# A change to a kernel

A Trainium2 kernel in raw Bass. Each change is traced through the code before it is run; then its result is given, and at the end why.

## The inputs

From the reference program:

~~~python
kernel_name = 'mk_lm_tower_d1_tok_ids768_r4_78b94b'
~~~

The reference program's inputs, by name, type and shape:

~~~text
x: int32 [16, 128]
mask_BS_i1_0: int32 [16, 128]
L0_tok_word_emb: float32 [50257, 192]
L0_tok_pos_emb: float32 [512, 192]
L0_tok_type_emb: float32 [2, 192]
L0_tok_ln_gamma: float32 [192]
L0_tok_ln_beta: float32 [192]
L0_attn_w_qkv: float32 [576, 192]
L0_attn_w_proj: float32 [192, 192]
L0_attn_b_proj: float32 [192]
L0_ffn_Wsc: float32 [192, 4]
L0_ffn_bsc: float32 [4]
L0_ffn_W1c: float32 [4, 192, 768]
L0_ffn_b1c: float32 [4, 768]
L0_ffn_W2c: float32 [4, 768, 192]
L0_ffn_b2c: float32 [4, 192]
L0_ffn_Wsu: float32 [192, 4]
L0_ffn_bsu: float32 [4]
L0_ffn_W1u: float32 [4, 192, 768]
L0_ffn_b1u: float32 [4, 768]
L0_ffn_W2u: float32 [4, 768, 192]
L0_ffn_b2u: float32 [4, 192]
~~~

## The kernel

This version passes the check below. Parts that the changes do not touch are left out, as marked.

~~~python
from contextlib import ExitStack
import concourse.bass as bass
from concourse import mybir
F32 = mybir.dt.float32
F16 = mybir.dt.float16
BF16 = mybir.dt.bfloat16
I32 = mybir.dt.int32
ALU = mybir.AluOpType
ACT = mybir.ActivationFunctionType
AX = mybir.AxisListType.X
ds = bass.ds
P = 128
SEQS = 16
NT = SEQS
N = NT * P
D = 192
D2 = D - P
DX = 2 * P
# ... lines 19 to 21 left out
CH = HEADS // RG
QC = CH * P
F = 768
FC = F // P
E = 4
CAP = N // E
LAG = 6
TC = NT + E - 1
TU = (N - CAP) // P + E - 1
TT = TC + TU
EPS = 1e-5
XS = 2.0 ** 11
VS = 2.0 ** -3
UN = 1.0 / (XS * XS)
# ... lines 36 to 39 left out
LEVELS = 7
STEPS = 15
# ... lines 42 to 44 left out
def upto(engine, semaphore, count):
    if not isinstance(count, int) or count > 0:
        engine.wait_ge(semaphore, count)
def clip(count, most):
    return min(count, most) if isinstance(count, int) else count
# ... lines 50 to 56 stand in the diff
        def sem(name):
            return ctx.enter_context(nc.semaphore(name))
        ident = sb("ident", [P, P], F32)
        before = sb("before", [P, P], F16)
# ... lines 61 to 65 left out
        iota_s = sb("iota_s", [P, P], F32)
# ... lines 67 to 72 stand in the diff
        pos_sb = sb("pos_sb", [P, D], F32)
        ty = sb("ty", [P, 2, D], F32)
        gamma_sb = sb("gamma_sb", [P, D], F32)
# ... lines 76 to 82 stand in the diff
        w_hi = sb("w_hi", [P, AC], F16)
# ... lines 84 to 119 left out
        xn2 = sb("xn2", [P, 2, DX], F32)
        x2t = sb("x2t", [P, 2, P], F32)
        logits = sb("logits", [P, NT, 2 * E], F32)
        R2 = NT * 2
        top = sb("top", [P, R2], F32)
        lg = sb("lg", [P, R2, E], F32)
# ... lines 126 to 139 stand in the diff
        above = sb("above", [P, 2, NT, E * STEPS], F16)
# ... lines 141 to 144 left out
        n_over = sb("n_over", [P, E], F32)
# ... lines 146 to 167 stand in the diff
        oh_s = st[:, 0:N // 2].bitcast(F16).rearrange("p (t s) -> p t s", t=NT)
        at0 = N // 2 + 3 * F
        oh_t = st[:, at0:at0 + NT * TC].rearrange("p (i t) -> p i t", i=NT)
        oh_m = st[:, at0 + NT * TC:at0 + 2 * NT * TC].bitcast(F16).rearrange("p (i a t) -> p i a t", i=NT, a=2)
        inv = sb("inv", [P, 2, TC], F32)
        empty = sb("empty", [P, TC], F32)
        out_f = sb("out_f", [P, TC], F32)
        experts = sb("experts", [1, TT], I32)
        idx_in = sb("idx_in", [P, TT], I32)
# ... lines 177 to 179 left out
        bank = ctx.enter_context(nc.psum_tensor("bank", [P, 8, 512], F32))
        V_BANK, X2_BANK, T_BANK, Q_BANK = 4, 5, 6, 7
        s_ids, s_emb, s_small, s_wqkv, s_biases, s_b2 = sem("s_ids"), sem("s_emb"), sem("s_small"), sem("s_wqkv"), sem("s_biases"), sem("s_b2")
# ... lines 183 to 188 left out
        s_const, s_pconst, s_types, s_pt = sem("s_const"), sem("s_pconst"), sem("s_types"), sem("s_pt")
        s_bproj, s_add, s_e, s_zero = sem("s_bproj"), sem("s_add"), sem("s_e"), sem("s_zero")
# ... lines 191 to 194 left out
        s_mv = [sem(f"s_mv{n}") for n in range(3)]
# ... lines 196 to 202 stand in the diff
        s_max = [sem(f"s_max{r}") for r in range(RG)]
# ... lines 204 to 207 left out
        s_O, s_rd, s_att = sem("s_O"), sem("s_rd"), sem("s_att")
        s_xn2 = sem("s_xn2")
# ... lines 210 to 215 stand in the diff
        s_rkx, s_rank = sem("s_rkx"), sem("s_rank")
        s_w1 = sem("s_w1")
        s_XT, s_xhi, s_xlo = sem("s_XT"), sem("s_xhi"), sem("s_xlo")
# ... lines 219 to 225 stand in the diff
                body(i)
        at_step = {i: n for n, i in enumerate((-2, -1, 1, 3, 5, 7, 9, 11))}
        at_tile = {i: 2 * E + n for n, i in enumerate((8, 11, 12, 13, 14, 15, 16, 17))}
        def lookup(engine, found, first, n):
            got = nc.values_load_multi_w_load_instructions(
                experts[0:1, ds(first, n)], engines=[engine], min_val=0, max_val=2 * E - 1,
                skip_runtime_bounds_check_because="a count of E - 1 comparisons, plus 0 or E")[1]
            for m in range(n):
                found[first + m] = got[m]
        block = ctx.enter_context(nc.Block())
        @block.sync
        def _(sp):
            sp.dma_start(ids_sb[:, :], ids).then_inc(s_ids, 16)
            sp.dma_start(pos_sb[:, :], pos).then_inc(s_emb, 16)
            sp.dma_start(wide(ty[:, :, :]), type_emb.broadcast_to([P, 2 * D])).then_inc(s_emb, 16)
            sp.dma_start(types_sb[:, :], types).then_inc(s_emb, 16)
            sp.dma_start(bproj_sb[:, :], b_proj.broadcast_to([P, D])).then_inc(s_bproj, 16)
            sp.dma_start(gamma_sb[:, :], gamma.broadcast_to([P, D])).then_inc(s_small, 16)
            sp.dma_start(beta_sb[:, :], beta.broadcast_to([P, D])).then_inc(s_small, 16)
# ... lines 245 to 251 stand in the diff
                sp.dma_start(w1_f[:, x % 2, :], wexp[:, x * WE:x * WE + 2 * F]).then_inc(s_exp[x % 2], 16)
            def load_second(x):
                sp.dma_start(e_2[:, x, :], wexp[:, x * WE + 2 * F:(x + 1) * WE]).then_inc(s_exp2, 16)
            load_first(0)
            load_first(1)
            def body(i):
# ... lines 258 to 262 left out
                if within(n, NT):
                    sp.wait_ge(s_h2, n + 1)
                    upto(sp, s_out0, 16 * n)
                    sp.dma_start(out[ds(n * P, P), :], h2[:, n % 2, :]).then_inc(s_out0, 16)
# ... lines 267 to 277 left out
        def _(pool):
# ... lines 279 to 283 left out
            pool.affine_select(out=ident[:, :], in_=ident[:, :], compare_op=ALU.not_equal, fill=1.0,
                               base=0, pattern=[[-1, P]], channel_multiplier=1).then_inc(s_const, 1)
            pool.affine_select(out=before[:, :], in_=ones[:, :], compare_op=ALU.is_gt, fill=0.0,
                               base=0, pattern=[[1, P]], channel_multiplier=-1).then_inc(s_const, 1)
# ... lines 288 to 306 left out
            def first_norm(n):
                pool.wait_ge(s_rs, n + 2)
                upto(pool, s_T, n - 1)
                at = (n + 1) % 2
                for lo, to in ((0, 0), (P, D)):
                    pool.tensor_scalar(xn[:, n % 2, to:to + D - lo], h[:, n, lo:], mv[:, at, 1, 0:1], rstd[:, at, 1:2],
                                       ALU.subtract, ALU.mult).then_inc(s_xn, 1)
            def second_norm(n):
# ... lines 315 to 317 left out
                at = (n + LAG) % 2
                pool.tensor_scalar(xn2[:, n % 2, 0:D], h2[:, n % 2, :], mv[:, at, 2, 0:1], rstd[:, at, 2:3],
                                   ALU.subtract, ALU.mult).then_inc(s_xn2, 1)
            pool.wait_ge(s_ids, 16)
# ... lines 322 to 327 stand in the diff
                if within(i + 4, NT + LAG):
# ... lines 329 to 334 left out
                    second_norm(i - 2)
# ... lines 336 to 349 stand in the diff
                if g in (0, TC):
                    pool.wait_ge(s_route, 1 + (g == TC))
                upto(pool, s_XT, g - GB + 1)
                pool.indirect_dma_start(
                    out=xg[:, g % GB, :], out_offset=None, in_=xrows,
                    in_offset=bass.IndirectOffsetOnAxis(ap=idx_in[:, g:g + 1], axis=0)).then_inc(s_gather[g % GB], 16)
            def scatter(o):
                if o in (0, TC):
                    pool.wait_ge(s_route_out, 1 + (o == TC))
                if o == TC:
                    for n in range(YB):
                        pool.wait_ge(s_scatter[n], 16 * len(range(n, TC, YB)))
# ... lines 362 to 376 left out
        def _(act_e):
# ... lines 378 to 384 left out
            def piece_hi(n):
# ... lines 386 to 389 left out
                else:
                    upto(act_e, s_esplit, n - 1)
                    act_e.activation(masked[:, :], w1_f[:, x % 2, F:2 * F], ACT.Copy,
                                     scale=low_rows[:, :]).then_inc(s_ehi, 1)
            def queries(n):
                if within(n, NT):
                    act_e.wait_ge(s_Q, n + 1)
                    act_e.activation(q_sb[:, n % 2, :], bank[:, Q_BANK, 0:QC], ACT.Copy,
                                     scale=low_heads[:, :]).then_inc(s_q, 1)
# ... lines 399 to 406 left out
            def turned(n, r):
                if within(n, NT):
                    act_e.wait_ge(s_PT[r], n + 1)
                    upto(act_e, s_O, n)
                    act_e.activation(probs_t[:, r, :, :].rearrange("p c k -> p (c k)"),
                                     bank[:, r, 0:QC], ACT.Copy).then_inc(s_PTe[r], 1)
            def rows_hi(n):
                if within(n, NT + 3):
                    act_e.wait_ge(s_T, n + 1)
                    upto(act_e, s_VY, n)
                    lo, hi = (0 if within(n, NT) else DX), (2 * DX if within(n - 3, NT) else DX)
                    act_e.activation(t_hi[:, lo:hi], bank[:, T_BANK, lo:hi], ACT.Copy, scale=XS).then_inc(s_Thi, 1)
# ... lines 419 to 425 stand in the diff
                if within(n, NT):
                    act_e.wait_ge(s_O, n + 1)
                    upto(act_e, s_OB, n)
                    act_e.activation(o_t[:, :], bank[:, Q_BANK, 0:QC], ACT.Copy).then_inc(s_OT, 1)
# ... lines 430 to 432 left out
            def body(i):
# ... lines 434 to 443 left out
                halves_hi(i)
# ... lines 445 to 451 stand in the diff
            def expert_hi(t):
                act_e.wait_ge(s_XT, t + 1)
                upto(act_e, s_H[1], t - 1)
                act_e.activation(xg_hi[:, t % 2, :], bank[:, 4, 0:DX], ACT.Copy,
                                 scale=XS).then_inc(s_xhi, 1)
            found = {}
            act_e.wait_ge(s_route, 1)
            lookup(mybir.EngineType.Activation, found, 0, TC)
# ... lines 460 to 468 stand in the diff
                    piece_hi(at_tile[t])
                upto(act_e, s_Y, t - 1)
                for half in range(2):
                    act_e.wait_ge(s_H[half], t + 1)
                    for f in range(half * 3, half * 3 + 3):
                        ins = act_e.activation(
# ... lines 475 to 477 left out
                            scale=UN)
                    ins.then_inc(s_g[half], 1)
        @block.vector
        def _(dve):
            stt = dve.scalar_tensor_tensor
            dve.wait_ge(s_const, 5)
            dve.tensor_scalar(low_heads_i[:, :], low_heads_i[:, :], HD, None, ALU.bitwise_and).then_inc(s_r, 1)
            dve.wait_ge(s_r, 1)
            dve.memset(v_sb[:, :, :, HD:], 1.0).then_inc(s_v, 1)
            dve.wait_ge(s_v, 1)
# ... lines 488 to 494 stand in the diff
            dve.tensor_copy(types_f[:, :], types_sb[:, :]).then_inc(s_types, 1)
            dve.wait_ge(s_pt, 2)
            dve.wait_ge(s_types, 1)
            dve.wait_ge(s_zero, 3)
            def projection_bias():
                dve.wait_ge(s_bproj, 16)
                dve.memset(row_xs[:, :], XS).then_inc(s_bias, 1)
                dve.tensor_scalar(bias_f[:, 0, :], bproj_sb[:, :], VS / UN / XS, None, ALU.mult).then_inc(s_bias, 1)
# ... lines 503 to 505 left out
                dve.tensor_tensor(bias_f[:, 1, :], bias_f[:, 0, :], bias_h[:, 0, :], ALU.subtract).then_inc(s_bias, 1)
                dve.tensor_scalar(bias_m[:, 0, :], bias_h[:, 0, :], ident[:, 0:1], None, ALU.mult).then_inc(s_bias, 1)
# ... lines 508 to 581 left out
            def normalised(n):
                if within(n, NT):
                    dve.wait_ge(s_OB, n + 1)
                    o = bank[:, X2_BANK, 0:QC].rearrange("p (h e) -> p h e", h=HEADS)
                    dve.reciprocal(rden[:, :, :], o[:, :, HD:HD + 1]).then_inc(s_rd, 1)
                    dve.wait_ge(s_rd, n + 1)
                    upto(dve, s_T, n + 3)
                    for h0, at in ((0, 0), (P // HD, D)):
                        g = HEADS - h0
                        dve.tensor_tensor(att[:, at:at + g * HD].rearrange("p (h e) -> p h e", h=g),
                                          o[:, h0:HEADS, 0:HD], rden[:, h0:HEADS, :].broadcast_to([P, g, HD]),
                                          ALU.mult).then_inc(s_att, 1)
            def residual(n):
                if within(n, NT):
                    dve.wait_ge(s_VY, n + 4)
                    upto(dve, s_out0, 16 * (n - 1))
                    upto(dve, s_xn2, n - 1)
                    stt(out=h2[:, n % 2, :], in0=bank[:, V_BANK, D:2 * D], scalar=UN / VS,
# ... lines 600 to 608 stand in the diff
            def maxima(n, r):
                if within(n, NT):
                    dve.wait_ge(s_S[r], n + 1)
                    upto(dve, s_P[r], n)
                    dve.tensor_reduce(negmax[:, r, :], bank[:, r, 0:QC].rearrange("p (c k) -> p c k", c=CH),
                                      AX, ALU.max, negate=True).then_inc(s_max[r], 1)
# ... lines 615 to 618 left out
            def stats_of_h2(n):
# ... lines 620 to 627 stand in the diff
                normalised(i - 1)
# ... lines 629 to 648 left out
            def own(*written):
                for ins in written:
# ... lines 651 to 690 stand in the diff
                    dve.tensor_tensor(late[:, 1, :, :], under[:, :, :], oh_r[:, :, 0, :], ALU.mult))
                own(dve.tensor_tensor(late[:, 2, :, :], late[:, 0, :, :], late[:, 1, :, :], ALU.add))
# ... lines 693 to 750 stand in the diff
                if level > 0:
                    dve.wait_ge(s_cnt, level)
                    own(stt(out=passed[:, old, :, 0:STEPS],
# ... lines 754 to 756 left out
                if level < LEVELS:
# ... lines 758 to 760 left out
                    dve.tensor_tensor(above[:, now, :, :].rearrange("p i (e m) -> p i e m", e=E),
                                      keys[:, :, :].unsqueeze(3).broadcast_to([P, NT, E, STEPS]),
                                      cand[:, now, :, :].unsqueeze(1).broadcast_to([P, NT, E, STEPS]),
                                      ALU.is_ge).then_inc(s_above, 1)
# ... lines 765 to 775 left out
            def rows_lo(t):
                dve.wait_ge(s_xhi, t + 1)
                stt(out=xg_lo[:, t % 2, :], in0=bank[:, 4, 0:DX], scalar=XS,
                    in1=xg_hi[:, t % 2, :], op0=ALU.mult, op1=ALU.subtract).then_inc(s_xlo, 1)
            def rows_out(o):
# ... lines 781 to 784 left out
                dve.tensor_tensor(yb[:, :], bank[:, 5, 0:D], wide(b2_sb[:, ds(found[o], 1), :]), ALU.add).then_inc(s_yb, 1)
# ... lines 786 to 788 left out
                dve.tensor_scalar(y[:, o % YB, :], yb[:, :], slot_scale[:, o:o + 1], None, ALU.mult).then_inc(s_y, 1)
            dve.wait_ge(s_b2, 16)
            found = {}
            dve.wait_ge(s_route, 1)
            lookup(mybir.EngineType.DVE, found, 0, TC)
            copy_w1(0)
# ... lines 795 to 803 stand in the diff
                    rows_lo(t + 1)
# ... lines 805 to 807 left out
                if t <= LEVELS:
                    thresholds(t)
# ... lines 810 to 821 stand in the diff
            pe.wait_ge(s_const, 5)
            def transposed(b, at, rows):
                pe.transpose(bank[:, b, at:at + P], rows[:, 0:P], ident[:, :])
# ... lines 825 to 871 left out
            def attended_t(n, first):
                if within(n, NT):
# ... lines 874 to 876 left out
                    pe.wait_ge(s_att, 2 * (n + 1))
                    ins = transposed(T_BANK, DX, att[:, :])
                    if not first or n + 3 >= NT:
                        ins.then_inc(s_T, 1)
# ... lines 881 to 887 stand in the diff
            def weighted(n):
                if within(n, NT):
# ... lines 890 to 892 left out
                    pe.wait_ge(s_q, clip(n + 2, NT))
# ... lines 894 to 906 left out
            def queries_of(n):
                if within(n, NT):
                    upto(pe, s_OT, n - 1)
                    heads_of(0, Q_BANK, s_Q)
            def turned_back(n):
# ... lines 912 to 925 stand in the diff
                                   ((x0h, hi), (x0h, lo), (x0l, hi), (x1h, mix), (x1l, mix)))
                    if within(m - 3, NT):
# ... lines 928 to 930 left out
                        hi, lo, mix = parts(2 * QC + D, D)
                        to = bank[:, V_BANK, D:2 * D]
                        pe.matmul(to, row_xs[:, :], bias_rows[:, :], start=True, stop=False)
# ... lines 934 to 953 stand in the diff
                keys_of(i + 1)
# ... lines 955 to 959 left out
            def counts(of, done):
                at = bank[:, 7, 0:(NT + 1) * E]
# ... lines 962 to 966 left out
                ins = pe.matmul(at, ones[:, :], of[:, NT:, :].broadcast_to([P, NT + 1, E]), start=False, stop=True)
                ins.then_inc(done, 1)
# ... lines 969 to 974 stand in the diff
                ins.then_inc(s_inv, 1)
            pe.wait_ge(s_ohx, 1)
            counts(ohx, s_pre)
# ... lines 978 to 980 left out
            pe.wait_ge(s_route, 1)
# ... lines 982 to 986 left out
            found = {}
            lookup(mybir.EngineType.PE, found, 0, TC)
# ... lines 989 to 997 stand in the diff
                    pe.wait_ge(s_above, t)
                    for n in range(NT):
                        ins = pe.matmul(bank[:, 6, 0:E * STEPS], ones[:, :], above[:, (t - 1) % 2, n, :],
                                        start=(n == 0), stop=(n == NT - 1))
                    ins.then_inc(s_cnt, 1)
                if t == LEVELS + 1:
                    pe.wait_ge(s_rkx, 1)
                    counts(rkx, s_rank)
# ... lines 1006 to 1012 stand in the diff
                    x0l, x1l = xg_lo[:, par, 0:P], xg_lo[:, par, P:DX]
# ... lines 1014 to 1022 left out
                if 0 <= t - 1:
# ... lines 1024 to 1026 left out
                    to = bank[:, 5, 0:D]
                    for c in range(FC):
                        ins = pe.matmul(to, act[:, 1 - par, c * P:(c + 1) * P],
# ... lines 1030 to 1037 stand in the diff
    from concourse import mybir as mb
    from concourse.bass_utils import run_bass_kernel_spmd as run
    a = {k: np.asarray(v) for k, v in inputs.items()}
    laid = {}
# ... lines 1042 to 1049 left out
    def halves(w):
        return np.stack([w[:P], np.concatenate([w[P:], w[P:]])])
    w = a["L0_attn_w_qkv"].T
    twice = [np.repeat(w[:, n * D:(n + 1) * D].reshape(D, HEADS, 1, HD), 2, axis=2).reshape(D, QC)
# ... lines 1054 to 1061 stand in the diff
        np.concatenate([*halves(w1[e]), w2[e].reshape(FC, P, D).transpose(1, 0, 2).reshape(P, FC * D)], axis=1)
        for e in range(2 * E)], axis=1)
    laid["b1"] = np.concatenate([a["L0_ffn_b1c"], a["L0_ffn_b1u"]]).reshape(2 * E, FC, P).transpose(2, 0, 1)
# ... lines 1065 to 1071 left out
    args.append(nc.dram_tensor("xrows", (N, DX), mb.dt.float32).ap())
# ... lines 1073 to 1076 left out
~~~

## The check

Each version is built for the chip and then run in the instruction-level simulator with its race detector on. The run must end, and the outputs must be finite and agree with the reference within bounds. A version can fail by a data race, a semaphore race, a deadlock, NaN or inf, wrong values, a read of memory that it has not written, or a refusal by the build. The simulator fills memory that was never written with NaN and refuses most reads of bytes that still belong to an earlier tile.

## Change 1, to the kernel above

~~~diff
--- before.py
+++ after.py
@@ -50,7 +50,7 @@
 def within(i, n):
     return not isinstance(i, int) or 0 <= i < n
 def build(nc, ids, types, word, pos, type_emb, gamma, beta, wqkvp, b_proj,
-          wr, br, wexp, b1, b2, xrows, out):
+          wr, wexp, b1, b2, xrows, out):
     with ExitStack() as ctx:
         def sb(name, shape, dt):
             return ctx.enter_context(nc.sbuf_tensor(name, shape, dt))
@@ -67,6 +67,8 @@
         iota_t = sb("iota_t", [P, TC], F32)
         token1 = sb("token1", [P, NT], F32)
         iota_m = sb("iota_m", [P, STEPS], F32)
+        ranked = sb("ranked", [P, E], F32)
+        iota_r = sb("iota_r", [P, NT], F32)
         ids_sb = sb("ids_sb", [P, NT], I32)
         types_sb = sb("types_sb", [P, NT], I32)
         types_f = sb("types_f", [P, NT], F32)
@@ -76,7 +78,6 @@
         beta_sb = sb("beta_sb", [P, D], F32)
         bproj_sb = sb("bproj_sb", [P, D], F32)
         wr_sb = sb("wr_sb", [P, 2, 2 * E], F32)
-        br_sb = sb("br_sb", [P, 2 * E], F32)
         b1_sb = sb("b1_sb", [P, 2 * E, FC], F32)
         b2_sb = sb("b2_sb", [P, 2 * E, D], F32)
         AC = 2 * QC + D + D
@@ -126,14 +127,14 @@
         ex = sb("ex", [P, R2, E], F32)
         den = sb("den", [P, R2], F32)
         rec = sb("rec", [P, R2], F32)
-        pr = sb("pr", [P, R2, E], F32)
+        ex_max = sb("ex_max", [P, R2], F32)
         pmax = sb("pmax", [P, R2], F32)
-        eq = sb("eq", [P, R2, E], F32)
-        seen = sb("seen", [P, 2, R2], F32)
         oh = sb("oh", [P, R2, E], F16)
         pm_rec = sb("pm_rec", [P, R2], F32)
         scale = sb("scale", [P, R2], F32)
-        pm_c = sb("pm_c", [P, NT], F32)
+        chosen = sb("chosen", [P, R2, E], F32)
+        first = sb("first", [P, R2], F32)
+        held = sb("held", [P, E, NT], F32)
         keys = sb("keys", [P, NT, E], F32)
         cand = sb("cand", [P, 2, E, STEPS], F32)
         passed = sb("passed", [P, 2, E, STEPS + 1], F32)
@@ -146,22 +147,18 @@
         late = sb("late", [P, 3, NT, E], F32)
         dropped = sb("dropped", [P, NT], F32)
         ohx = sb("ohx", [P, NT + 1, E], F16)
-        tot = sb("tot", [P, E], F32)
-        tiles_i = sb("tiles_i", [P, E], I32)
         ends = sb("ends", [P, 3, 2 * E], F32)
         ge = sb("ge", [P, TC, E - 1], F32)
         tile_e = sb("tile_e", [P, TC], F32)
         pos2 = sb("pos2", [P, NT, E], F32)
         pos3 = sb("pos3", [P, NT, E], F32)
-        slot = sb("slot", [P, NT], F32)
-        slot_i = sb("slot_i", [P, NT], I32)
+        slot_i = sb("slot_i", [P, 2, NT], I32)
         slot_hi = sb("slot_hi", [P, NT], I32)
         slot_lo = sb("slot_lo", [P, NT], I32)
-        slot_hf = sb("slot_hf", [P, NT], F32)
-        slot_lf = sb("slot_lf", [P, NT], F32)
         valid = sb("valid", [P, NT], F32)
         tokv = sb("tokv", [P, NT], F32)
         scv = sb("scv", [P, NT], F32)
+        scale_c = scale[:, :].rearrange("p (i r) -> p i r", r=2)[:, :, 0]
         st = stage
         bias_f = st[:, 2 * AC:2 * AC + 2 * D].rearrange("p (a d) -> p a d", a=2)
         bias_m = st[:, 2 * AC + 2 * D:2 * AC + 4 * D].rearrange("p (a d) -> p a d", a=2)
@@ -196,7 +193,7 @@
         s_ve, s_rs = sem("s_ve"), sem("s_rs")
         s_hg, s_h, s_bias, s_xn = sem("s_hg"), sem("s_h"), sem("s_bias"), sem("s_xn")
         s_T, s_Thi, s_Tlo = sem("s_T"), sem("s_Thi"), sem("s_Tlo")
-        s_Q, s_K, s_VY = sem("s_Q"), sem("s_K"), sem("s_VY")
+        s_Q, s_K, s_VY, s_R = sem("s_Q"), sem("s_K"), sem("s_VY"), sem("s_R")
         s_q, s_k = sem("s_q"), sem("s_k")
         s_v, s_h2 = sem("s_v"), sem("s_h2")
         s_S = [sem(f"s_S{r}") for r in range(RG)]
@@ -210,6 +207,8 @@
         s_X2, s_x2t, s_lg = sem("s_X2"), sem("s_x2t"), sem("s_lg")
         s_r = sem("s_r")
         s_ex = sem("s_ex")
+        s_top = sem("s_top")
+        s_shifted, s_pperm_in, s_pperm = sem("s_shifted"), sem("s_pperm_in"), sem("s_pperm")
         s_ohx, s_pre, s_perm, s_inv = sem("s_ohx"), sem("s_pre"), sem("s_perm"), sem("s_inv")
         s_route, s_route_out = sem("s_route"), sem("s_route_out")
         s_above, s_cnt = sem("s_above"), sem("s_cnt")
@@ -219,7 +218,7 @@
         s_H = [sem("s_H0"), sem("s_H1")]
         s_g = [sem("s_g0"), sem("s_g1")]
         s_Y, s_yb, s_y = sem("s_Y"), sem("s_yb"), sem("s_y")
-        N_CONST = 9
+        N_CONST = 11
         wide = lambda t: t.rearrange("p t d -> p (t d)")
         def each_step(body):
             for i in range(-9, NT + 9):
@@ -245,7 +244,6 @@
             sp.dma_start(st[:, 0:AC], wqkvp[0]).then_inc(s_wqkv, 16)
             sp.dma_start(st[:, AC:2 * AC], wqkvp[1]).then_inc(s_wqkv, 16)
             sp.dma_start(wr_sb[:, :, :], wr).then_inc(s_biases, 16)
-            sp.dma_start(br_sb[:, :], br.broadcast_to([P, 2 * E])).then_inc(s_biases, 16)
             sp.dma_start(b1_sb[:, :, :], b1).then_inc(s_biases, 16)
             def load_first(x):
                 upto(sp, s_esplit, 2 * (x - 1))
@@ -322,6 +320,11 @@
             word_rows(0)
             word_rows(1)
             word_rows(2)
+            for table, pattern, base, each in ((iota_s, [[1, P]], 0, 0), (iota_t, [[1, TC]], 0, 0),
+                                               (token1, [[P, NT]], 1, 1), (iota_m, [[1, STEPS]], 1, 0),
+                                               (ranked, [[-1, E]], E, 0), (iota_r, [[P, NT]], 0, 0)):
+                pool.iota(table[:, :], pattern=pattern, base=base, channel_multiplier=each,
+                          allow_small_or_imprecise_dtypes=True).then_inc(s_const, 1)
             pool.wait_ge(s_pt, 2)
             pool.wait_ge(s_zero, 3)
             def body(i):
@@ -336,14 +339,9 @@
                 if within(i + 6, NT):
                     embedding(i + 6)
             each_step(body)
-            pool.iota(iota_s[:, :], pattern=[[1, P]], base=0, channel_multiplier=0,
-                      allow_small_or_imprecise_dtypes=True).then_inc(s_const, 1)
-            pool.iota(iota_t[:, :], pattern=[[1, TC]], base=0, channel_multiplier=0,
-                      allow_small_or_imprecise_dtypes=True).then_inc(s_const, 1)
-            pool.iota(token1[:, :], pattern=[[P, NT]], base=1, channel_multiplier=1,
-                      allow_small_or_imprecise_dtypes=True).then_inc(s_const, 1)
-            pool.iota(iota_m[:, :], pattern=[[1, STEPS]], base=1, channel_multiplier=0,
-                      allow_small_or_imprecise_dtypes=True).then_inc(s_const, 1)
+            pool.wait_ge(s_pperm_in, 1)
+            pool.tensor_tensor(oh_m[:, :, 1, 0:TC], oh_t[:, :, 0:TC],
+                               scale_c.unsqueeze(2).broadcast_to([P, NT, TC]), ALU.mult).then_inc(s_pperm, 1)
             pool.wait_ge(s_x, 32 * NT)
             pool.wait_ge(s_out0, 16 * NT)
             def gather(g):
@@ -419,7 +417,7 @@
             def second_rows(n):
                 if within(n, NT):
                     act_e.wait_ge(s_X2, n + 1)
-                    upto(act_e, s_VY, n + 5)
+                    upto(act_e, s_R, n)
                     act_e.activation(x2t[:, :, :].rearrange("p a t -> p (a t)"), bank[:, X2_BANK, 0:DX],
                                      ACT.Copy).then_inc(s_x2t, 1)
             def attended(n):
@@ -445,7 +443,7 @@
                 rows_hi(i + 1)
                 second_rows(i - 4)
             each_step(body)
-            act_e.wait_ge(s_r, 3)
+            act_e.wait_ge(s_shifted, 1)
             act_e.activation(ex[:, :, :], lg[:, :, :], ACT.Exp).then_inc(s_ex, 1)
             act_e.activation(warm[:, :], ident[0:1, 0:1], ACT.Gelu).then_inc(s_warm, 1)
             act_e.wait_ge(s_warm, 2)
@@ -460,9 +458,9 @@
             expert_hi(0)
             for t in range(TT):
                 par = t % 2
-                if t == TC - 1:
+                if TC - 5 <= t < TC:
                     act_e.wait_ge(s_route, 2)
-                    lookup(mybir.EngineType.Activation, found, TC, TU)
+                    lookup(mybir.EngineType.Activation, found, TC + 3 * (t - TC + 5), 3)
                 if t + 1 < TT:
                     expert_hi(t + 1)
                 if t in at_tile:
@@ -488,7 +486,7 @@
             dve.tensor_scalar(low_heads[:, :], low_heads_i[:, :], UN * SCORE / HD, None, ALU.mult).then_inc(s_dconst, 1)
             dve.memset(mv[:, :, :, :].rearrange("p a m c -> p (a m c)"), 1.0).then_inc(s_zero, 1)
             for n in range(2):
-                dve.memset(xn2[:, n, D:DX], 0.0).then_inc(s_zero, 1)
+                dve.memset(xn2[:, n, D:DX], 1.0).then_inc(s_zero, 1)
             dve.wait_ge(s_emb, 16 * 3)
             dve.tensor_tensor(pos_sb[:, :], pos_sb[:, :], ty[:, 0, :], ALU.add).then_inc(s_pt, 1)
             dve.tensor_tensor(ty[:, 1, :], ty[:, 1, :], ty[:, 0, :], ALU.subtract).then_inc(s_pt, 1)
@@ -600,9 +598,9 @@
                         in1=h[:, n, :], op0=ALU.mult, op1=ALU.add).then_inc(s_h2, 1)
             def logits_out(n):
                 if within(n, NT):
-                    dve.wait_ge(s_VY, n + 6)
+                    dve.wait_ge(s_R, n + 1)
                     dve.tensor_copy(wide(logits[:, ds(n, 1), :]),
-                                    bank[:, V_BANK, QC:QC + 2 * E]).then_inc(s_lg, 1)
+                                    bank[:, X2_BANK, QC:QC + 2 * E]).then_inc(s_lg, 1)
             def halves_lo(i):
                 if i in at_step:
                     piece_lo(at_step[i])
@@ -620,8 +618,8 @@
                 bn_stats(2, h2[:, n % 2, :], s_h2, n)
             def body(i):
                 bn_aggr(2, i - 3, (i - 3 + LAG) % 2, s_xn2, i - 3 - 1)
+                logits_out(i - 5)
                 maxima(i, 3)
-                logits_out(i - 5)
                 maxima(i, 2)
                 values_out(i)
                 keys_out(i + 1)
@@ -651,40 +649,38 @@
                     ins.then_inc(s_r, 1)
                 count[0] += len(written)
                 dve.wait_ge(s_r, count[0])
-            dve.wait_ge(s_lg, NT)
-            dve.wait_ge(s_biases, 16 * 3)
             by_router = logits[:, :, :].rearrange("p i (r e) -> p (i r) e", r=2)
             spread = lambda t, n: t.unsqueeze(2).broadcast_to([P, n, E])
-            own(dve.tensor_tensor(logits[:, :, :], logits[:, :, :],
-                                  br_sb[:, :].unsqueeze(1).broadcast_to([P, NT, 2 * E]), ALU.add))
-            dve.tensor_reduce(top[:, :], by_router, AX, ALU.max).then_inc(s_rd, 1)
-            dve.wait_ge(s_rd, NT + 1)
-            own(dve.tensor_tensor(lg[:, :, :], by_router, spread(top[:, :], R2), ALU.subtract))
-            dve.wait_ge(s_ex, 1)
-            own(dve.tensor_reduce(den[:, :], ex[:, :, :], AX, ALU.add))
-            own(dve.reciprocal(rec[:, :], den[:, :]))
-            own(dve.tensor_tensor(pr[:, :, :], ex[:, :, :], spread(rec[:, :], R2), ALU.mult))
-            own(dve.tensor_reduce(pmax[:, :], pr[:, :, :], AX, ALU.max))
+            in_order = lambda t, n: t.unsqueeze(1).broadcast_to([P, n, E])
             common = pmax[:, :].rearrange("p (i r) -> p i r", r=2)[:, :, 0]
-            own(dve.tensor_tensor(eq[:, :, :], pr[:, :, :], spread(pmax[:, :], R2), ALU.is_equal))
-            own(dve.tensor_copy(oh[:, :, 0], eq[:, :, 0]),
-                dve.tensor_tensor(oh[:, :, 1], eq[:, :, 1], eq[:, :, 0], ALU.is_gt),
-                dve.tensor_tensor(seen[:, 0, :], eq[:, :, 1], eq[:, :, 0], ALU.max),
-                dve.reciprocal(pm_rec[:, :], pmax[:, :]))
-            own(dve.tensor_tensor(oh[:, :, 2], eq[:, :, 2], seen[:, 0, :], ALU.is_gt),
-                dve.tensor_tensor(seen[:, 1, :], eq[:, :, 2], seen[:, 0, :], ALU.max),
-                dve.tensor_tensor(scale[:, :], pmax[:, :], pm_rec[:, :], ALU.mult))
-            own(dve.tensor_tensor(oh[:, :, 3], eq[:, :, 3], seen[:, 1, :], ALU.is_gt),
-                dve.memset(ohx[:, NT, :], 0.0),
+            oh_r = oh[:, :, :].rearrange("p (i r) e -> p i r e", r=2)
+            scale_r = scale[:, :].rearrange("p (i r) -> p i r", r=2)
+            chosen_c = chosen[:, :, :].rearrange("p (i r) e -> p i r e", r=2)[:, :, 0, :]
+            first_c = first[:, :].rearrange("p (i r) -> p i r", r=2)[:, :, 0]
+            own(dve.memset(ohx[:, NT, :], 0.0),
                 dve.memset(passed[:, 0, :, STEPS], 0.0),
                 dve.memset(ends[:, :, 0:E], 0.0))
             dve.wait_ge(s_const, N_CONST)
-            oh_r = oh[:, :, :].rearrange("p (i r) e -> p i r e", r=2)
-            scale_r = scale[:, :].rearrange("p (i r) -> p i r", r=2)
-            def route_in(u):
-                if u == 0:
-                    dve.tensor_copy(ohx[:, 0:NT, :], oh_r[:, :, 0, :]).then_inc(s_ohx, 1)
-                    return
+            dve.wait_ge(s_lg, NT)
+            own(dve.tensor_reduce(top[:, :], by_router, AX, ALU.max))
+            dve.tensor_tensor(lg[:, :, :], by_router, spread(top[:, :], R2), ALU.subtract).then_inc(s_shifted, 1)
+            dve.wait_ge(s_shifted, 1)
+            own(stt(out=chosen[:, :, :], in0=lg[:, :, :], scalar=0.0, in1=in_order(ranked[:, :], R2),
+                    op0=ALU.is_ge, op1=ALU.mult))
+            own(dve.tensor_reduce(first[:, :], chosen[:, :, :], AX, ALU.max))
+            dve.tensor_tensor(ohx[:, 0:NT, :], chosen_c, spread(first_c, NT), ALU.is_equal).then_inc(s_ohx, 1)
+            own(dve.tensor_tensor(oh[:, :, :], chosen[:, :, :], spread(first[:, :], R2), ALU.is_equal))
+            dve.wait_ge(s_ex, 1)
+            own(dve.tensor_reduce(den[:, :], ex[:, :, :], AX, ALU.add),
+                dve.tensor_reduce(ex_max[:, :], ex[:, :, :], AX, ALU.max))
+            def probabilities_1():
+                own(dve.reciprocal(rec[:, :], den[:, :]))
+            def probabilities_2():
+                own(dve.tensor_tensor(pmax[:, :], ex_max[:, :], rec[:, :], ALU.mult))
+                own(dve.reciprocal(pm_rec[:, :], pmax[:, :]))
+            def probabilities_3():
+                own(dve.tensor_tensor(scale[:, :], pmax[:, :], pm_rec[:, :], ALU.mult))
+            def route_in():
                 dve.wait_ge(s_rank, 1)
                 own(stt(out=late[:, 0, :, :], in0=bank[:, 7, 0:NT * E].rearrange("p (i e) -> p i e", e=E),
                         scalar=float(CAP), in1=rkx[:, 0:NT, :], op0=ALU.is_ge, op1=ALU.mult),
@@ -693,58 +689,72 @@
                 own(dve.tensor_reduce(dropped[:, :], late[:, 2, :, :], AX, ALU.add))
                 dve.tensor_tensor(ohx[:, 0:NT, :], oh_r[:, :, 1, :], spread(dropped[:, :], NT),
                                   ALU.mult).then_inc(s_ohx, 1)
-            def route_tiles(u):
-                n_t, t0 = (TC, 0) if u == 0 else (TU, TC)
-                dve.wait_ge(s_ohx, u + 1)
+            def route_kept():
+                dve.wait_ge(s_ohx, 2)
                 own(dve.tensor_reduce(valid[:, :], ohx[:, 0:NT, :], AX, ALU.add))
                 own(dve.tensor_tensor(tokv[:, :], token1[:, :], valid[:, :], ALU.mult),
-                    dve.tensor_tensor(scv[:, :], scale_r[:, :, u], valid[:, :], ALU.mult))
+                    dve.tensor_tensor(scv[:, :], scale_r[:, :, 1], valid[:, :], ALU.mult))
+            pre = bank[:, 7, 0:NT * E].rearrange("p (i e) -> p i e", e=E)
+            def route_ranks(u):
                 dve.wait_ge(s_pre, u + 1)
-                own(dve.tensor_scalar(tot[:, :], bank[:, 7, NT * E:(NT + 1) * E], float(P - 1), None, ALU.add))
-                own(dve.tensor_copy(tiles_i[:, :], tot[:, :]))
-                own(dve.tensor_scalar(tiles_i[:, :], tiles_i[:, :], 7, None, ALU.logical_shift_right))
-                own(dve.tensor_copy(ends[:, 0, E:], tiles_i[:, :]))
-                own(dve.tensor_tensor(ends[:, 1, E:], ends[:, 0, E:], ends[:, 0, E - 1:2 * E - 1], ALU.add))
+                own(dve.tensor_tensor(pos3[:, :, :], pre, ohx[:, 0:NT, :], ALU.mult),
+                    dve.tensor_tensor(held[:, :, :], bank[:, 7, NT * E:(NT + 1) * E].unsqueeze(2).broadcast_to([P, E, NT]),
+                                      iota_r[:, :].unsqueeze(1).broadcast_to([P, E, NT]), ALU.is_gt))
+                with nc.allow_low_precision(reason="sums of one whole number and zeros"):
+                    own(dve.tensor_reduce(ends[:, 0, E:], held[:, :, :], AX, ALU.add),
+                        dve.tensor_reduce(slot_i[:, 0, :], pos3[:, :, :], AX, ALU.add))
+                own(dve.tensor_tensor(ends[:, 1, E:], ends[:, 0, E:], ends[:, 0, E - 1:2 * E - 1], ALU.add),
+                    dve.tensor_scalar(slot_lo[:, :], slot_i[:, 0, :], P - 1, None, ALU.bitwise_and))
+            def route_tiles(u):
                 own(dve.tensor_tensor(ends[:, 2, E:], ends[:, 1, E:], ends[:, 1, E - 2:2 * E - 2], ALU.add))
-                pre = bank[:, 7, 0:NT * E].rearrange("p (i e) -> p i e", e=E)
+                own(stt(out=pos2[:, :, :], in0=in_order(ends[:, 2, E - 1:2 * E - 1], NT),
+                        scalar=float(P), in1=pre, op0=ALU.mult, op1=ALU.add))
+                own(dve.tensor_tensor(pos3[:, :, :], pos2[:, :, :], ohx[:, 0:NT, :], ALU.mult))
+                with nc.allow_low_precision(reason="sums of one whole number and zeros"):
+                    own(dve.tensor_reduce(slot_i[:, 1, :], pos3[:, :, :], AX, ALU.add))
+                own(dve.tensor_scalar(slot_hi[:, :], slot_i[:, 1, :], 7, None, ALU.logical_shift_right))
+            def route_experts(u):
+                n_t, t0 = (TC, 0) if u == 0 else (TU, TC)
                 own(dve.tensor_tensor(ge[:, 0:n_t, :], iota_t[:, 0:n_t].unsqueeze(2).broadcast_to([P, n_t, E - 1]),
-                                      ends[:, 2, E:2 * E - 1].unsqueeze(1).broadcast_to([P, n_t, E - 1]), ALU.is_ge),
-                    stt(out=pos2[:, :, :], in0=ends[:, 2, E - 1:2 * E - 1].unsqueeze(1).broadcast_to([P, NT, E]),
-                        scalar=float(P), in1=pre, op0=ALU.mult, op1=ALU.add))
-                own(dve.tensor_reduce(tile_e[:, 0:n_t], ge[:, 0:n_t, :], AX, ALU.add),
-                    dve.tensor_tensor(pos3[:, :, :], pos2[:, :, :], ohx[:, 0:NT, :], ALU.mult))
-                own(dve.tensor_scalar(experts[0:1, t0:t0 + n_t], tile_e[0:1, 0:n_t], float(E * u), None, ALU.add),
-                    dve.tensor_reduce(slot[:, :], pos3[:, :, :], AX, ALU.add))
-            def route_one_hots(u):
+                                      ends[:, 2, E:2 * E - 1].unsqueeze(1).broadcast_to([P, n_t, E - 1]), ALU.is_ge))
+                own(dve.tensor_reduce(tile_e[:, 0:n_t], ge[:, 0:n_t, :], AX, ALU.add))
+                own(dve.tensor_scalar(experts[0:1, t0:t0 + n_t], tile_e[0:1, 0:n_t], float(E * u), None, ALU.add))
+            def one_hot_hi(u):
                 n_t = TC if u == 0 else TU
-                own(dve.tensor_copy(slot_i[:, :], slot[:, :]))
-                own(dve.tensor_scalar(slot_hi[:, :], slot_i[:, :], 7, None, ALU.logical_shift_right),
-                    dve.tensor_scalar(slot_lo[:, :], slot_i[:, :], P - 1, None, ALU.bitwise_and))
-                own(dve.tensor_copy(slot_hf[:, :], slot_hi[:, :]),
-                    dve.tensor_copy(slot_lf[:, :], slot_lo[:, :]))
-                own(dve.tensor_tensor(oh_t[:, :, 0:n_t], slot_hf[:, :].unsqueeze(2).broadcast_to([P, NT, n_t]),
-                                      iota_t[:, 0:n_t].unsqueeze(1).broadcast_to([P, NT, n_t]), ALU.is_equal),
-                    dve.tensor_tensor(oh_s[:, :, :], slot_lf[:, :].unsqueeze(2).broadcast_to([P, NT, P]),
-                                      iota_s[:, :].unsqueeze(1).broadcast_to([P, NT, P]), ALU.is_equal))
-                for a, value in enumerate((tokv, scv)):
-                    ins = dve.tensor_tensor(oh_m[:, :, a, 0:n_t], oh_t[:, :, 0:n_t],
-                                            value[:, :].unsqueeze(2).broadcast_to([P, NT, n_t]), ALU.mult)
-                ins.then_inc(s_perm, 1)
+                ins = dve.tensor_tensor(oh_t[:, :, 0:n_t], slot_hi[:, :].unsqueeze(2).broadcast_to([P, NT, n_t]),
+                                        iota_t[:, 0:n_t].unsqueeze(1).broadcast_to([P, NT, n_t]), ALU.is_equal)
+                if u == 0:
+                    ins.then_inc(s_pperm_in, 1)
+                    dve.wait_ge(s_pperm_in, 1)
+                else:
+                    own(ins)
+            def one_hot_lo():
+                return dve.tensor_tensor(oh_s[:, :, :], slot_lo[:, :].unsqueeze(2).broadcast_to([P, NT, P]),
+                                         iota_s[:, :].unsqueeze(1).broadcast_to([P, NT, P]), ALU.is_equal)
+            def one_hot_of(a, value, n_t):
+                return dve.tensor_tensor(oh_m[:, :, a, 0:n_t], oh_t[:, :, 0:n_t],
+                                         value.unsqueeze(2).broadcast_to([P, NT, n_t]), ALU.mult)
             def route_out(u):
                 n_t, t0 = (TC, 0) if u == 0 else (TU, TC)
                 dve.wait_ge(s_inv, u + 1)
+                dve.tensor_scalar(idx_in[:, t0:t0 + n_t], bank[:, 7, 256:256 + n_t], -1.0, 0.0, ALU.add,
+                                  ALU.max).then_inc(s_route, 1)
                 own(dve.tensor_copy(inv[:, :, 0:n_t],
                                     bank[:, 7, 256:256 + 2 * n_t].rearrange("p (a t) -> p a t", a=2)))
-                dve.tensor_scalar(idx_in[:, t0:t0 + n_t], inv[:, 0, 0:n_t], -1.0, 0.0, ALU.add,
-                                  ALU.max).then_inc(s_route, 1)
                 own(dve.tensor_scalar(empty[:, 0:n_t], inv[:, 0, 0:n_t], 0.0, float(2 * N), ALU.is_equal, ALU.mult),
                     dve.tensor_copy(slot_scale[:, t0:t0 + n_t], inv[:, 1, 0:n_t]))
                 own(stt(out=out_f[:, 0:n_t], in0=inv[:, 0, 0:n_t], scalar=-1.0, in1=empty[:, 0:n_t],
                         op0=ALU.add, op1=ALU.add))
                 dve.tensor_copy(idx_out[:, t0:t0 + n_t], out_f[:, 0:n_t]).then_inc(s_route_out, 1)
-            route_in(0)
+            probabilities_1()
+            probabilities_2()
+            route_ranks(0)
             route_tiles(0)
-            route_one_hots(0)
+            probabilities_3()
+            one_hot_hi(0)
+            one_hot_of(0, token1[:, :], TC)
+            one_hot_lo().then_inc(s_perm, 1)
+            route_experts(0)
             route_out(0)
             def thresholds(level):
                 now, old = level % 2, (level - 1) % 2
@@ -795,9 +805,9 @@
             own(dve.tensor_tensor(keys[:, :, :], oh_r[:, :, 0, :], spread(common, NT), ALU.mult))
             rows_lo(0)
             for t in range(TT + 2):
-                if t == TC - 1:
+                if TC - 5 <= t < TC:
                     dve.wait_ge(s_route, 2)
-                    lookup(mybir.EngineType.DVE, found, TC, TU)
+                    lookup(mybir.EngineType.DVE, found, TC + 3 * (t - TC + 5), 3)
                 if 0 <= t - 2:
                     rows_out(t - 2)
                 if t + 1 < TT:
@@ -810,12 +820,18 @@
                 if t == LEVELS:
                     ranks_in()
                 if t == LEVELS + 1:
-                    route_in(1)
+                    route_in()
                 if t == LEVELS + 2:
+                    route_kept()
+                    route_ranks(1)
                     route_tiles(1)
+                    route_experts(1)
                 if t == LEVELS + 3:
-                    route_one_hots(1)
-                if t == LEVELS + 4:
+                    one_hot_hi(1)
+                    one_hot_of(0, tokv[:, :], TU)
+                    one_hot_of(1, scv[:, :], TU)
+                    one_hot_lo().then_inc(s_perm, 1)
+                if t == LEVELS + 5:
                     route_out(1)
         @block.tensor
         def _(pe):
@@ -881,7 +897,7 @@
             def second_t(n):
                 if within(n, NT):
                     pe.wait_ge(s_xn2, n + 1)
-                    upto(pe, s_x2t, n)
+                    upto(pe, s_lg, n)
                     pe.wait_ge(s_att, 2 * clip(n + 3, NT))
                     ins = transposed(X2_BANK, 0, xn2[:, n % 2, :])
                     ins.then_inc(s_X2, 1)
@@ -912,14 +928,14 @@
                 if within(n, NT):
                     pe.wait_ge(s_OT, n + 1)
                     upto(pe, s_x2t, n - 2)
+                    upto(pe, s_lg, n - 3)
                     for c in range(CH):
                         ins = pe.transpose(bank[:, X2_BANK, c * P:(c + 1) * P], o_t[:, c * P:(c + 1) * P], ident[:, :])
                     ins.then_inc(s_OB, 1)
             def values_of(m):
-                if within(m, NT + 5):
+                if within(m, NT + 3):
                     upto(pe, s_v, clip(m, NT) + 1)
                     upto(pe, s_h2, clip(m - 3, NT))
-                    upto(pe, s_lg, m - 5)
                     if within(m, NT):
                         hi, lo, mix = parts(2 * QC, D)
                         ins = five(bank[:, V_BANK, 0:D],
@@ -934,20 +950,24 @@
                         for lhs, rhs in ((a0h, hi), (a0h, lo), (a0l, hi), (a1h, mix)):
                             pe.matmul(to, lhs, rhs, start=False, stop=False)
                         ins = pe.matmul(to, a1l, mix, start=False, stop=True)
-                    if within(m - 5, NT):
-                        if m == 5:
-                            pe.wait_ge(s_biases, 16 * 3)
-                        pe.wait_ge(s_x2t, m - 4)
-                        at = bank[:, V_BANK, QC:QC + 2 * E]
-                        pe.matmul(at, x2t[:, 0, :], wr_sb[:, 0, :], start=True, stop=False)
-                        ins = pe.matmul(at, x2t[:, 1, :], wr_sb[:, 1, :], start=False, stop=True)
                     ins.then_inc(s_VY, 1)
+            def router(n):
+                if within(n, NT):
+                    if n == 0:
+                        pe.wait_ge(s_biases, 16 * 2)
+                    pe.wait_ge(s_x2t, n + 1)
+                    upto(pe, s_lg, n)
+                    pe.wait_ge(s_att, 2 * clip(n + 4, NT))
+                    at = bank[:, X2_BANK, QC:QC + 2 * E]
+                    pe.matmul(at, x2t[:, 0, :], wr_sb[:, 0, :], start=True, stop=False)
+                    pe.matmul(at, x2t[:, 1, :], wr_sb[:, 1, :], start=False, stop=True).then_inc(s_R, 1)
             def body(i):
                 turn(i - 1, 3)
                 turn(i - 1, 2)
                 values_of(i)
                 embedded_t(i + 1, True)
                 attended_t(i - 2, False)
+                router(i - 5)
                 scores(i)
                 second_t(i - 4)
                 weighted(i - 1)
@@ -969,6 +989,8 @@
             def invert(u):
                 n_t = TC if u == 0 else TU
                 pe.wait_ge(s_perm, u + 1)
+                if u == 0:
+                    pe.wait_ge(s_pperm, 1)
                 at = bank[:, 7, 256:256 + 2 * n_t].rearrange("p (a t) -> p a t", a=2)
                 for n in range(NT):
                     ins = pe.matmul(at, oh_s[:, n, :], oh_m[:, n, :, 0:n_t], start=(n == 0), stop=(n == NT - 1))
@@ -989,9 +1011,9 @@
             rows_t(0)
             for t in range(TT + 1):
                 par = t % 2
-                if t == TC - 1:
+                if TC - 5 <= t < TC:
                     pe.wait_ge(s_route, 2)
-                    lookup(mybir.EngineType.PE, found, TC, TU)
+                    lookup(mybir.EngineType.PE, found, TC + 3 * (t - TC + 5), 3)
                 if t + 1 < TT:
                     rows_t(t + 1)
                 if 1 <= t <= LEVELS:
@@ -1006,7 +1028,7 @@
                 if t == LEVELS + 2:
                     pe.wait_ge(s_ohx, 2)
                     counts(ohx, s_pre)
-                if t == LEVELS + 4:
+                if t == LEVELS + 5:
                     invert(1)
                 if t < TT:
                     x0h, x1h = xg_hi[:, par, 0:P], xg_hi[:, par, P:DX]
@@ -1030,8 +1052,7 @@
                                         wide(e_2[:, ds(found[o], 1), c * D:(c + 1) * D]),
                                         start=(c == 0), stop=(c == FC - 1))
                     ins.then_inc(s_Y, 1)
-_ORDER = ["ids", "types", "word", "pos", "type_emb", "gamma", "beta", "wqkvp", "b_proj", "wr", "br",
-          "wexp", "b1", "b2"]
+_ORDER = ["ids", "types", "word", "pos", "type_emb", "gamma", "beta", "wqkvp", "b_proj", "wr", "wexp", "b1", "b2"]
 def kernel(**inputs):
     import numpy as np
     import concourse.bacc as bacc
@@ -1054,8 +1075,8 @@
              for n in range(2)]
     laid["wqkvp"] = halves(np.concatenate(twice + [w[:, 2 * D:], a["L0_attn_w_proj"].T], axis=1))
     wr = np.concatenate([a["L0_ffn_Wsc"], a["L0_ffn_Wsu"]], axis=1)
-    laid["wr"] = np.stack([wr[:P], np.concatenate([wr[P:], np.zeros_like(wr[P:])])]).transpose(1, 0, 2)
-    laid["br"] = np.concatenate([a["L0_ffn_bsc"], a["L0_ffn_bsu"]])[None]
+    br = np.concatenate([a["L0_ffn_bsc"], a["L0_ffn_bsu"]])[None]
+    laid["wr"] = np.stack([wr[:P], np.concatenate([wr[P:], br, np.zeros_like(wr[P + 1:])])]).transpose(1, 0, 2)
     w1 = np.concatenate([a["L0_ffn_W1c"], a["L0_ffn_W1u"]])
     w2 = np.concatenate([a["L0_ffn_W2c"], a["L0_ffn_W2u"]])
     laid["wexp"] = np.concatenate([
~~~

### Trace

1. Hunks in order.
 - `br` leaves `build`.
 - New tables `ranked` and `iota_r`; `br_sb`, `pr`, `eq`, `seen`, `slot_hf` and others go; `slot_i` gains a plane.
 - New semaphores `s_R`, `s_top`, `s_shifted`, `s_pperm_in`, `s_pperm`; `N_CONST` is 11.
 - sp drops the `br` load, so `s_biases` ends at 32.
 - Pool issues six iotas before the steps, then one multiply into `oh_m[:, :, 1, :]`.
 - ACT's `second_rows` waits on `s_R`, the Exp on `s_shifted`.
 - Lookups are split into five of three.
 - `xn2` padding becomes 1.0 and `br` becomes a row of `wr`.
 - Router matmuls move from V_BANK 4 to X2_BANK 5, with waits in `second_t`, `turned_back` and `router`.
 - DVE routing is rewritten; `invert(1)` and `route_out(1)` move to t = 12.

2. Constants. The old total was 9: five early plus four iotas. Now it is 5 + 6 = 11, equal to `N_CONST`. The two printed waits at 5 rely on the first five increments; the iotas follow `word_rows` on the Pool queue, after the printed early `s_const` increments, and the Trainium skill gives GpSimd as FIFO. The routing waits for all 11 before reading `ranked`, `iota_r`, `iota_t`. `ranked` is 4,3,2,1 and `iota_r` is 0,128,...,1920.

3. Bias by padding. `second_norm` writes `xn2[..., 0:D]`, columns 0–191, so column 192 stays 1.0. After the two transposes it is row 64 of chunk 1. `wr` chunk 1 is 64 rows, `br`, then 63 zero rows: 128 in all, with `br` at row 64. The other ones meet zeros. Could the ones reach `xrows` and the experts? Expert weights duplicate `w[P:]`, so gathered columns 192–255 need a copy of columns 128–191. `s_x` reaches `32 * NT`, two DMAs per tile, which fits a separate store of that copy. The store lines are left out; zero padding would not have supplied that copy either.

4. Is bank 5 shared safely? `QC` is a multiple of 128 and the router adds columns `QC:QC+8` in the same bank, so order must cover the whole bank. Accessors in the steps: PE `router`, `second_t`, `turned_back`; ACT `second_rows`; DVE `normalised`, `logits_out`. Middle trip i = 8:
 - `router(3)` waits `s_x2t` 4 (ACT has read tile 3), `s_lg` 3, and `s_att` 14, so `normalised(6)` is over.
 - `second_t(4)` waits `s_lg` 4, so `logits_out(3)` is finished; its old `s_x2t` 4 wait is implied by `router(3)`.
 - `turned_back(7)` (the index its `n - 2` wait fits) waits `s_x2t` 5 and `s_lg` 4, so tile 4's ACT read and tile 3's logits read are over before it writes.
 No engine reads bank 5 while PE writes it, and ACT and DVE reads are separated by those PE waits. The skill's PSUM page makes even read against read a collision; the `s_lg` wait in `second_t` orders `logits_out(3)` before `second_rows(4)`.

5. Ends of that loop. First: `second_t(0)` at i = 4 needs `s_att` 6, then `turned_back(3)` needs `s_x2t` 1, then `router(0)` at i = 5 needs `s_att` 8. Last: `second_t(15)` at i = 19 and `router(15)` at i = 20 clip to `s_att` 32. The `first_mm` clear of bank 5 by `router` harms nothing, since its two matmuls are adjacent and everything else there in the steps is a transpose.

6. Deadlock in the steps? DVE body i reaches `logits_out(i-5)` before `maxima(i,3)`; it needs `router(i-5)`, issued before `scores(i)`. `router(i-5)` needs `normalised(i-2)` from DVE body i-1. `second_rows(i-4)` needs `s_R` i-4, already issued before `second_t(i-4)`; `x2t` is therefore not overwritten under `router`. `values_of` now ends at m = 18, giving `s_VY` 19, exactly `residual(15)`'s `n + 4`. No cycle in the printed waits.

7. `s_biases`: PE waits 32, the sum of `wr` and `b1`. ACT's read of `b1_sb` follows through `s_R`, `s_lg`, `s_shifted`.

8. Routing values. `lg` is 0 at the maximum, so `chosen` is the rank there and 0 elsewhere (4 to 1 are distinct); equality with `first` gives the first maximum only. `ex_max * rec` equals the old maximum of products. `held` counts i with `tot > 128*i`, which is ceil(tot/128) up to 2048. `slot_lo` from the prefix alone is right because `ends * P` is a multiple of 128. In pass 1, dropped rows have slot 0 but `tokv` and `scv` are 0. Each DVE instruction has at most one PSUM tensor (`pre` or totals with an SBUF partner). Integer `slot_hi` and `slot_lo` against fp32 iotas: the skill says integer operands are converted to fp32, exact below 2^24. The int32 sums stand inside `allow_low_precision`.

9. Read-after-write on DVE: `lg` waits `s_shifted`; `oh_t` waits `s_pperm_in` or `own`; every other dependent pair has `own`. `ohx` is read in `route_ranks(0)` after `s_pre` 1, which PE raises only after `s_ohx` 1. `count` starts at 1, as the old ACT wait at 3 shows.

10. Pool multiply. `scale` finishes under `own` before `one_hot_hi(0)` raises `s_pperm_in`; Pool waits it, reads `oh_t`, writes plane 1. DVE writes plane 0 at once: bytes 0–37 against 38–75 of each 76-byte row, so no byte is shared. PE waits both `s_perm` 1 and `s_pperm` 1. Pass 1 rewrites `oh_t` and plane 1 long after `s_inv` 1, which lies behind Pool's increment.

11. `s_route` now rises before the `inv` copy reads bank 7. Can PE write bank 7 under it? The next printed bank 7 write is `counts(rkx)` at t = 8 behind `s_rkx`, which `ranks_in` leads up to later on the DVE queue. In pass 0, `route_experts` after `s_perm` touches no PSUM. The `experts` row is written under `own` before `s_route`.

12. Second pass timing. `s_perm` 2 comes at DVE t = 10, PE inverts at t = 12 after only `rows_t(13)`, DVE `route_out(1)` is at t = 12, and all engines wait `s_route` 2 at t = 14. Lookups cover 19 + 3·0 to 19 + 3·4 + 2 = 33, and TU = 15. The lookahead of Pool's `gather(19)` is partly left out, and nothing printed closes a loop.

13. Forecast: no fault found. The riskiest new access is the router's write into bank 5, closed by `pe.wait_ge(s_att, 2 * clip(n + 4, NT))` and the `s_lg` waits around it. Left-out waits on `s_biases` and builder rules on mixed dtypes remain small risks.

Verdict before the run: it passes the check (chance of passing: 80 in 100).

### Result

The version passed the check. It also gave the right result on a Trainium2 chip.

## Why change 1 passed

A near version failed with a data race:

~~~text
PsumBankConflict: PSUM bank conflict (core 0): DVE READ(bank) and the earlier PE WRITE(bank) both use PSUM bank 4, partitions 0-31, and nothing orders them: the earlier instruction is PE instruction #430 and engine DVE is only synchronized with PE instructions through #428.
Prior Instruction I-5787 :  PE Matmult out=[dt.float32@bank_set+2432:[[4096, 128], [1, 8]]] in=[dt.float32@wr_sb_set+8:[[16, 128], [1, 8]], dt.float32@x2t_set+128:[[256, 128], [1, 128]]] start_tensor_calc=False stop_tensor_calc=True tile_size=(128, 128) tile_position=(0, 0)  update:S[s_R]++1
[cut]
~~~

From that version to this one (the hunks that bear on the fault; one other is left out):

~~~diff
--- before.py
+++ after.py
@@ -601,5 +601,5 @@
                     dve.wait_ge(s_R, n + 1)
                     dve.tensor_copy(wide(logits[:, ds(n, 1), :]),
-                                    bank[:, V_BANK, QC:QC + 2 * E]).then_inc(s_lg, 1)
+                                    bank[:, X2_BANK, QC:QC + 2 * E]).then_inc(s_lg, 1)
             def halves_lo(i):
                 if i in at_step:
@@ -898,5 +898,5 @@
                 if within(n, NT):
                     pe.wait_ge(s_xn2, n + 1)
-                    upto(pe, s_x2t, n)
+                    upto(pe, s_lg, n)
                     pe.wait_ge(s_att, 2 * clip(n + 3, NT))
                     ins = transposed(X2_BANK, 0, xn2[:, n % 2, :])
@@ -929,9 +929,10 @@
                     pe.wait_ge(s_OT, n + 1)
                     upto(pe, s_x2t, n - 2)
+                    upto(pe, s_lg, n - 3)
                     for c in range(CH):
                         ins = pe.transpose(bank[:, X2_BANK, c * P:(c + 1) * P], o_t[:, c * P:(c + 1) * P], ident[:, :])
                     ins.then_inc(s_OB, 1)
             def values_of(m):
-                if within(m, NT + 5):
+                if within(m, NT + 3):
                     upto(pe, s_v, clip(m, NT) + 1)
                     upto(pe, s_h2, clip(m - 3, NT))
@@ -950,14 +951,15 @@
                             pe.matmul(to, lhs, rhs, start=False, stop=False)
                         ins = pe.matmul(to, a1l, mix, start=False, stop=True)
-                    if within(m, NT + 3):
-                        ins.then_inc(s_VY, 1)
-                    if within(m - 5, NT):
-                        if m == 5:
-                            pe.wait_ge(s_biases, 16 * 2)
-                        pe.wait_ge(s_x2t, m - 4)
-                        upto(pe, s_lg, m - 5)
-                        at = bank[:, V_BANK, QC:QC + 2 * E]
-                        pe.matmul(at, x2t[:, 0, :], wr_sb[:, 0, :], start=True, stop=False)
-                        pe.matmul(at, x2t[:, 1, :], wr_sb[:, 1, :], start=False, stop=True).then_inc(s_R, 1)
+                    ins.then_inc(s_VY, 1)
+            def router(n):
+                if within(n, NT):
+                    if n == 0:
+                        pe.wait_ge(s_biases, 16 * 2)
+                    pe.wait_ge(s_x2t, n + 1)
+                    upto(pe, s_lg, n)
+                    pe.wait_ge(s_att, 2 * clip(n + 4, NT))
+                    at = bank[:, X2_BANK, QC:QC + 2 * E]
+                    pe.matmul(at, x2t[:, 0, :], wr_sb[:, 0, :], start=True, stop=False)
+                    pe.matmul(at, x2t[:, 1, :], wr_sb[:, 1, :], start=False, stop=True).then_inc(s_R, 1)
             def body(i):
                 turn(i - 1, 3)
@@ -966,4 +968,5 @@
                 embedded_t(i + 1, True)
                 attended_t(i - 2, False)
+                router(i - 5)
                 scores(i)
                 second_t(i - 4)
~~~

The riskiest place is the PSUM bank of the router's 8 logits columns. In this version `router` writes them to bank 5 (`at = bank[:, X2_BANK, QC:QC + 2 * E]`), so in `values_of` `ins.then_inc(s_VY, 1)` sits on the last bank 4 matmul. A DVE reader released by `s_VY` is therefore ordered after every bank 4 write of that call.

The near version raised `s_VY` first, then issued the two router matmuls into V_BANK, bank 4, with only `s_R` on the last. The message names that last one, #430 (`wr_sb_set+8`, `x2t_set+128`, `S[s_R]++1`), against a DVE read synchronized only through #428, likely the matmul carrying `s_VY`. The reader is not named; likely `residual`, and not `logits_out`, which waits `s_R`. In the kernel before the change `s_VY` stood on the last router matmul and covered it.

Moving to bank 5 is safe through `pe.wait_ge(s_att, 2 * clip(n + 4, NT))` in `router`, the `s_x2t` waits in `router` and `turned_back`, and the `s_lg` waits in `router`, `second_t` and `turned_back`; dropping any of them is not run. The rule, from the PSUM page and the message: accesses by two engines to one bank and quadrant need an order, even at disjoint columns.

The trace in hindsight. Step 4 decided it: recounted, `router(3)` waits `s_x2t` 4, `s_lg` 3 and `s_att` 14, and `second_t(4)` waits `s_lg` 4, so bank 5 is ordered. The trace checked bank 5 but never said why bank 4 is safe: step 6 counts `s_VY` to 19 without noting that it covers every bank 4 write of `values_of`.

Step 12 is false in "all engines wait `s_route` 2 at t = 14": the printed loops show ACT, DVE and PE; Pool waits in `gather` at g == TC.

Step 8 has the rows of pass 1 the wrong way round: `ohx` is multiplied by `dropped`, so the rows with `dropped` 1 get slots, and the rows with `dropped` 0 have slot 0 and zero `tokv` and `scv`. Step 9 is false in "every other dependent pair has `own`": in pass 1 the read of `ohx` in `route_kept` is ordered by `dve.wait_ge(s_ohx, 2)`.

Steps 2 and 3 rested on left-out lines (early `s_const` increments, the `xrows` store); step 4 guessed the index of `turned_back`. The pass settles those doubts and the mixed dtypes for this check, and the chip result was right too.

To carry over. When matmuls are added or moved behind a semaphore increment in a PSUM bank, check every reader of that bank and quadrant on other engines: its wait must cover the last write there, not only the columns it reads, or those matmuls must wait for the reader, as `router` waits `s_att`.
